# Rebalanced tail of the second GNN layer: PReLU epilogue split over the scalar and vector engines, reordered layernorm statistics, new column split for the last first-phase step

A Trainium2 kernel in raw Bass, reviewed for correctness before it was run.

## The reference

~~~python
import numpy as np
import jax
import jax.numpy as jnp
def _softmax(x, axis=-1):
    return jax.nn.softmax(x, axis=axis)
def _gelu(x):
    return jax.nn.gelu(x, approximate=True)
def _silu(x):
    return jax.nn.silu(x)
def _sigmoid(x):
    return jax.nn.sigmoid(x)
def _layernorm(x, axis=-1, eps=1e-05):
    m = jnp.mean(x, axis=axis, keepdims=True)
    v = jnp.var(x, axis=axis, keepdims=True)
    return (x - m) / jnp.sqrt(v + eps)
def _scatter_add(tgt, idx, src, axis=0):
    return tgt.at[idx].add(src)
def _segment_sum(src, seg, n):
    return jax.ops.segment_sum(src, seg, n)
kernel_name = 'mk_gnn_preln_d2_gnn_r8_896af3'
def setup_inputs(seed: int=0):
    np.random.seed(seed)
    _w = jnp.asarray
    def _rec_inputs():
        import jax
        import jax.numpy as jnp
        _gk = jax.random.key(seed)
        x = -8.776e-05 + 1 * jax.random.normal(jax.random.fold_in(_gk, 1), (1250, 512), jnp.float32)
        _s = jax.random.randint(jax.random.fold_in(_gk, 2), (20000,), 0, 1250, jnp.int32)
        _d = jax.random.randint(jax.random.fold_in(_gk, 3), (20000,), 0, 1250, jnp.int32)
        _loop = jnp.arange(1250, dtype=jnp.int32)
        src = jnp.concatenate([_s, _d, _loop])
        dst = jnp.concatenate([_d, _s, _loop])
        _o = jnp.argsort(dst, stable=True)
        src = src[_o]
        dst = dst[_o]
        edge_weight = jax.random.uniform(jax.random.fold_in(_gk, 13), (41250,), jnp.float32, 0.0, 0.999998)
        return (x, src, dst, edge_weight)
    x, src, dst, edge_weight = _rec_inputs()
    def _L0_gnn_setup():
        import jax, jax.numpy as jnp
        import numpy as np
        N_NODES = 1250
        N_EDGES = 20000
        D_FEAT = 512
        OUT_CH = 512
        key = jax.random.key(seed)
        k1, k2, k3, k4 = jax.random.split(key, 4)
        x = jax.random.normal(k1, (N_NODES, D_FEAT), dtype=jnp.float32)
        edge_index = jax.random.randint(k2, (N_EDGES, 2), 0, N_NODES, dtype=jnp.int64)
        W = jax.random.normal(k3, (OUT_CH, 2 * D_FEAT), dtype=jnp.float32) / np.sqrt(2 * D_FEAT)
        b = jax.random.normal(k4, (OUT_CH,), dtype=jnp.float32) * 0.01
        return {'x': x, 'edge_index': edge_index, 'num_local_nodes': N_NODES, 'W': W, 'b': b}
    _L0_gnn_all = _L0_gnn_setup()
    _L0_gnn_in = {k: v for k, v in _L0_gnn_all.items() if k in ('W', 'b')}
    del _L0_gnn_all
    def _L1_gnn_setup():
        import jax, jax.numpy as jnp
        import numpy as np
        N_NODES = 12500
        N_EDGES = 50000
        IN_FT = 512
        OUT_FT = 512
        key = jax.random.key(seed)
        k_feat, k_ei, k_ew, k_w, k_a = jax.random.split(key, 5)
        feat = jax.random.normal(k_feat, (N_NODES, IN_FT), dtype=jnp.float32)
        edge_index = jax.random.randint(k_ei, (2, N_EDGES), 0, N_NODES, dtype=jnp.int64)
        edge_weight = jax.random.uniform(k_ew, (N_EDGES,), dtype=jnp.float32)
        bound = float(np.sqrt(6.0 / (IN_FT + OUT_FT)))
        W = jax.random.uniform(k_w, (OUT_FT, IN_FT), dtype=jnp.float32, minval=-bound, maxval=bound)
        alpha = jnp.array(0.25, dtype=jnp.float32)
        return {'feat': feat, 'edge_index': edge_index, 'edge_weight': edge_weight, 'num_nodes': N_NODES, 'W': W, 'alpha': alpha}
    _L1_gnn_all = _L1_gnn_setup()
    _L1_gnn_in = {k: v for k, v in _L1_gnn_all.items() if k in ('W', 'alpha')}
    del _L1_gnn_all
    return {'x': x, 'src': src, 'dst': dst, 'edge_weight': edge_weight, 'L0_gnn_W': _L0_gnn_in['W'], 'L0_gnn_b': _L0_gnn_in['b'], 'L1_gnn_W': _L1_gnn_in['W'], 'L1_gnn_alpha': _L1_gnn_in['alpha']}
def reference(x, src, dst, edge_weight, L0_gnn_W, L0_gnn_b, L1_gnn_W, L1_gnn_alpha):
    import jax
    import jax.numpy as jnp
    def _L0_gnn_ref(x, edge_index, num_local_nodes, W, b):
        import jax, jax.numpy as jnp
        import numpy as np
        N_NODES = 1250
        N_EDGES = 20000
        D_FEAT = 512
        OUT_CH = 512
        src = edge_index[:, 0]
        tgt = edge_index[:, 1]
        x_i = x[src]
        x_j = x[tgt]
        x_ij = jnp.concatenate([x_i, x_j], axis=1)
        m_ij = jax.nn.relu(x_ij @ W.T + b)
        out = jax.ops.segment_sum(m_ij, src, num_segments=num_local_nodes)
        return out
    def _L1_gnn_ref(feat, edge_index, edge_weight, num_nodes, W, alpha):
        import jax, jax.numpy as jnp
        import numpy as np
        N_NODES = 12500
        N_EDGES = 50000
        IN_FT = 512
        OUT_FT = 512
        h = jnp.einsum('ni,oi->no', feat, W)
        row, col = (edge_index[0], edge_index[1])
        msgs = h[row] * edge_weight[:, None]
        out = jax.ops.segment_sum(msgs, col, num_segments=num_nodes)
        return jnp.where(out >= 0, out, alpha * out)
    edge_index = jnp.stack([src, dst])
    edge_index_t = jnp.stack([src, dst], axis=1)
    h = jnp.maximum(_layernorm(x, axis=-1), 0.0)
    x = x + _L0_gnn_ref(h, edge_index_t, 1250, L0_gnn_W, L0_gnn_b)
    h = jnp.maximum(_layernorm(x, axis=-1), 0.0)
    x = x + _L1_gnn_ref(h, edge_index, edge_weight, 1250, L1_gnn_W, L1_gnn_alpha)
    return x
_drawn_inputs = setup_inputs
def setup_inputs(seed=0):
    import zlib
    import numpy as np
    out = dict(_drawn_inputs(seed))
    spreads = {}
    factors = {'L0_gnn_b': 3.811}
    for name, (base, spread) in spreads.items():
        noise = np.random.default_rng([zlib.crc32(name.encode()), seed]).standard_normal(out[name].shape)
        drawn = base * np.exp(spread * noise) if base else spread * noise
        out[name] = jnp.asarray(drawn.astype(out[name].dtype))
    for name, factor in factors.items():
        out[name] = (out[name] * factor).astype(out[name].dtype)
    return out
~~~

## The kernel before

This version passed the check below.

Parts that the change does not touch are left out, as marked.

~~~python
from contextlib import ExitStack
import concourse.bass as bass
from concourse import mybir
ALU = mybir.AluOpType
ACT = mybir.ActivationFunctionType
AX = mybir.AxisListType
F32 = mybir.dt.float32
F32R = mybir.dt.float32r
BF16 = mybir.dt.bfloat16
F16 = mybir.dt.float16
I32 = mybir.dt.int32
P = 128
N = 1250
D = 512
E = 41250
BN = 125
NBLK = N // BN
NBKT = NBLK * NBLK
EROWS = 125
ECOLS = E // EROWS
TILE = 128
GRP = 4
PAIR = 2
MAXT = (E + (TILE - 1) * NBKT) // TILE + NBLK * (PAIR - 1)
NGRP = -(-MAXT // GRP)
NT = NGRP * GRP
FIELDS = 2
COUNT_COLS = 15
NCOUNT = ECOLS // COUNT_COLS
ACT_COUNT = 8
DVE_COUNT = NCOUNT - ACT_COUNT
CCOL = 15
DMA_COLS = 10
PE_COLS = CCOL - DMA_COLS
COLS_BETWEEN = (range(0, 2), range(2, 4), range(4, 6), range(6, 8), range(8, 10))
COLS_BETWEEN_LAST = (range(0, 1), range(1, 2), range(2, 3), range(3, 4), range(4, 10))
PIECES = 5
RING = 5
NEXT = 3
NCHUNK = ECOLS // CCOL
UNROLL = 4
KC = D // P
OHW = BN + 1
MAGIC = 12582912.0
EPS = 1e-5
IN_RANGE = "the offsets come from counts of started blocks and buckets, 1 to 10 or 100 by construction"
assert EROWS * ECOLS == E and NCOUNT * COUNT_COLS == ECOLS and NCHUNK * CCOL == ECOLS and NCHUNK == 2 * (NBLK + 1) and (NGRP - 4) % UNROLL == 0
def build(nc, x, src, dst, edge_weight, w0, b0, w1, alpha, out):
    table_dram = nc.dram_tensor("edge_table", [P * NT, FIELDS], F32).ap()
    with ExitStack() as top:
        def sb(name, shape, dt, scope=top, side="left"):
            return scope.enter_context(nc.sbuf_tensor(name, shape, dt, side=side))
        def sem(name):
            return top.enter_context(nc.semaphore(name))
        S = sb("S", [P, NBLK, D], F32)
        ident = sb("ident", [P, P], F32)
        iota = sb("iota", [P, NT], F32)
        local_s = sb("local_s", [P, NT], F32)
        local_d = sb("local_d", [P, NT], F32)
        weight_h = sb("weight_h", [P, NT], F32R)
        weight_l = sb("weight_l", [P, NT], F32)
        expand_at = sb("expand_at", [1, NGRP, 2 * GRP], I32)
        gather_at = sb("gather_at", [1, NGRP, 2 * GRP], I32)
        ident_b = sb("ident_b", [P, P], BF16)
        alpha_t = sb("alpha_t", [P, 1], F32)
        minus_no = sb("minus_no", [P, 1], F32)
        eps_t = sb("eps_t", [P, 1], F32)
        neg_mean = sb("neg_mean", [P, NBLK], F32)
        rstd = sb("rstd", [P, NBLK], F32)
        shift = sb("shift", [P, NBLK], F32)
        scope_ab = ExitStack()
        a_hi = sb("a_hi", [BN, NBLK * D], F32R, scope_ab, "right")
        a_lo = sb("a_lo", [BN, NBLK * D], F32R, scope_ab, "right")
        b_hi = sb("b_hi", [BN, NBLK * D], F32R, scope_ab, "right")
        b_lo = sb("b_lo", [BN, NBLK * D], F32R, scope_ab, "right")
        with ExitStack() as scope:
# ... lines 77 to 118 left out
            bkt_small = sb1("bkt_small", [NBKT, 8], F32)
            w_in = sb1("w_in", [P, KC, 2 * D], F32)
            w0T = sb1("w0T", [P, 2 * KC, D], F32)
            apart = [w0T.rearrange("p c d -> p (c d)")[0:EROWS, k * 3 * D:k * 3 * D + COUNT_COLS * NBKT]
                     .rearrange("p (c b) -> p c b", c=COUNT_COLS) for k in range(2)]
            bias_row = sb1("bias_row", [1, D], F32)
            n_bkt, t1, t2, t3, src_start, col_base, dst_coef, all_one = (bkt_small[:, i:i + 1] for i in range(8))
            h1 = sb1("h1", [BN, D], F32)
            h1T = sb1("h1T", [P, KC, BN], F32)
            gate = sb1("gate", [P, 2], F32)
            sums = sb1("sums", [BN, 3, NBLK], F32)
            psum = scope.enter_context(nc.psum_tensor("psum1", [P, 8, 512], F32))
# ... lines 131 to 185 left out
            with nc.Block() as block:
                @block.sync
                def _(sp):
# ... lines 189 to 193 left out
                    sp.dma_start(bias_row[:], b0.rearrange("(a d) -> a d", a=1)).then_inc(small_in, 16)
                    sp.dma_start(alpha_t[:], alpha.rearrange("(a d) -> a d", a=1).to_broadcast([P, 1])).then_inc(small_in, 16)
                    sp.wait_ge(cleared, 1)
                    sp.dma_start(table_dram.rearrange("(p t) f -> p (t f)", p=P),
# ... lines 198 to 205 left out
                def _(pool):
# ... lines 207 to 229 left out
                    def own(ins):
                        steps[0] += 1
                        ins.then_inc(pool_own, 1)
                        pool.wait_ge(pool_own, steps[0])
                    own(pool.tensor_scalar(blk_b[:], blk_a[:], -float(BN), 1.0, ALU.mult, ALU.add))
                    own(pool.tensor_tensor(blk_b[:], blk_b[:], node_f[:], ALU.add))
                    own(pool.tensor_copy(pieces[:, :, 0], blk_b[:, 0, :]))
                    own(pool.tensor_scalar(pieces[:, :, 1], blk_b[:, 1, :], float(TILE), None, ALU.mult))
                    own(pool.tensor_tensor(payload[:, :, 0], pieces[:, :, 0], pieces[:, :, 1], ALU.add))
                    pool.wait_ge(weight_in, 16)
# ... lines 240 to 246 left out
                    pool.memset(all_one, 1.0).then_inc(payload_done, 1)
                    own(pool.tensor_scalar(t1, n_bkt, -(NBLK - 1) / 2, 1.0 / NBLK, ALU.add, ALU.mult))
                    own(pool.tensor_scalar(t2, t1, MAGIC, None, ALU.add))
                    own(pool.tensor_scalar(t3, t2, -MAGIC, -float(NBLK), ALU.add, ALU.mult))
                    own(pool.tensor_tensor(t1, n_bkt, t3, ALU.add))
                    own(pool.tensor_scalar(t2, t1, -1.0, 1.0, ALU.mult, ALU.add))
                    own(pool.tensor_scalar(src_start, t2, 0.0, None, ALU.max))
                    pool.tensor_scalar(dst_coef, src_start, -float(NBLK), 1.0, ALU.mult, ALU.add).then_inc(table_coef, 1)
                    pool.wait_ge(cleared_dram, 16)
                    with pool.Fori(0, NCHUNK // 2) as it:
                        for k in range(2):
# ... lines 258 to 260 left out
                            for c in range(DMA_COLS):
                                pool.indirect_dma_start(
                                    table_dram[:, :], bass.IndirectOffsetOnAxis(ap=stage_row[k][:, c:c + 1], axis=0),
                                    stage_pay[k][:, c, :], None).then_inc(scattered[k], 16)
                    pool.wait_ge(weights_ready, 1)
                    own(pool.tensor_copy(weight_h[:], weight_all))
                    pool.tensor_tensor(weight_l[:], weight_all, weight_h[:].bitcast(F32), ALU.subtract)
                @block.vector
                def _(dve):
# ... lines 270 to 278 left out
                    own(dve.tensor_copy(node_f[:, 1, :], dst_i[:]))
                    own(dve.tensor_scalar(blk_a[:], node_f[:], -(BN - 1) / 2, 1.0 / BN, ALU.add, ALU.mult))
                    own(dve.tensor_scalar(blk_b[:], blk_a[:], MAGIC, None, ALU.add))
                    own(dve.tensor_scalar(blk_a[:], blk_b[:], -MAGIC, None, ALU.add))
                    dve.scalar_tensor_tensor(out=bucket[:], in0=blk_a[:, 0, :], scalar=float(NBLK),
                                             in1=blk_a[:, 1, :], op0=ALU.mult, op1=ALU.add).then_inc(bucket_ready, 1)
                    dve.wait_ge(bucket_ready, 1)
                    dve.wait_ge(consts, 1)
# ... lines 287 to 296 left out
                    dve.wait_ge(totals, 1)
                    own(dve.tensor_scalar(zt[:], total_ps, (TILE - 1) / 2, 1.0 / TILE, ALU.add, ALU.mult))
                    own(dve.tensor_scalar(tiles_to[:], zt[:], MAGIC, None, ALU.add))
                    own(dve.tensor_scalar(tiles_of[:], tiles_to[:], -MAGIC, None, ALU.add))
                    in_blk, pair_a, pair_b, pair_to, start = (blk_small[:, k, :] for k in range(5))
                    own(dve.tensor_reduce(in_blk, tiles_of.rearrange("p (s d) -> p s d", s=NBLK), AX.X, ALU.add))
                    own(dve.tensor_scalar(pair_a, in_blk, (PAIR - 1) / 2, 1.0 / PAIR, ALU.add, ALU.mult))
                    own(dve.tensor_scalar(pair_b, pair_a, MAGIC, None, ALU.add))
                    own(dve.tensor_scalar(pair_a, pair_b, -MAGIC, None, ALU.add))
                    own(dve.tensor_tensor_scan(pair_to, ones_row[:, 0:NBLK], pair_a, 0.0, ALU.mult, ALU.add))
                    own(dve.tensor_tensor(pair_b, pair_to, pair_a, ALU.subtract))
                    own(dve.tensor_tensor_scan(tiles_to[:], ones_row[:], tiles_of[:], 0.0, ALU.mult, ALU.add))
                    own(dve.tensor_tensor(zt[:], tiles_to[:], tiles_of[:], ALU.subtract))
                    first_of_blk = zt.rearrange("p (s d) -> p s d", s=NBLK)[:, :, 0]
                    own(dve.scalar_tensor_tensor(out=start, in0=pair_b, scalar=float(PAIR), in1=first_of_blk,
                                                 op0=ALU.mult, op1=ALU.subtract))
                    own(dve.tensor_tensor(tile_base.rearrange("p (s d) -> p s d", s=NBLK),
                                          zt.rearrange("p (s d) -> p s d", s=NBLK),
                                          start.unsqueeze(2).to_broadcast([EROWS, NBLK, NBLK]), ALU.add))
                    dve.scalar_tensor_tensor(out=slot_next[0][:], in0=tile_base[:], scalar=float(TILE), in1=above_ps,
                                             op0=ALU.mult, op1=ALU.add).then_inc(slot_step, 1)
                    def hot_column(m, k, i, first):
                        r = (k * PE_COLS + i) % RING
# ... lines 320 to 325 left out
                    def slots_of_chunk(it, k, first=False, behind=True):
# ... lines 327 to 347 left out
                        if not (first and k == 0):
                            dve.wait_ge(staged, m * 2)
                        dve.tensor_scalar(whole, slot[k][:], -(TILE - 1) / 2, 1.0 / TILE, ALU.add, ALU.mult).then_inc(slot_math, 1)
                        dve.wait_ge(slot_math, m * 4 + 1)
                        dve.tensor_scalar(shifted, whole, MAGIC, None, ALU.add).then_inc(slot_math, 1)
                        dve.wait_ge(slot_math, m * 4 + 2)
                        dve.tensor_scalar(tile_no[k][:], shifted, -MAGIC, None, ALU.add).then_inc(slot_math, 1)
                        dve.wait_ge(slot_math, m * 4 + 3)
                        dve.scalar_tensor_tensor(out=lane[k][:], in0=tile_no[k][:], scalar=-float(TILE), in1=slot[k][:],
                                                 op0=ALU.mult, op1=ALU.add).then_inc(slot_math, 1)
                        if first and k == 0:
                            dve.wait_ge(payload_done, 1)
# ... lines 360 to 363 left out
                        dve.scalar_tensor_tensor(out=stage_row[k][:], in0=lane[k][:, 0:DMA_COLS], scalar=float(NT),
                                                 in1=tile_no[k][:, 0:DMA_COLS], op0=ALU.mult, op1=ALU.add).then_inc(staged, 1)
                        cols = pieces[:, k * CCOL + DMA_COLS:(k + 1) * CCOL, :] if first else \
                            pieces[:, bass.ds(m * CCOL + DMA_COLS, PE_COLS), :]
# ... lines 368 to 371 left out
                    dve.wait_ge(base_out, 1)
                    dve.tensor_scalar(started[:], iota[0:NBKT, :], col_base, None, ALU.is_ge).then_inc(started_ready, 1)
                    dve.wait_ge(std_ready, 1)
                    dve.reciprocal(rstd[0:BN, :], sums[:, 2, :]).then_inc(rstd_ready, 1)
                    dve.wait_ge(rstd_ready, 1)
                    dve.tensor_tensor(shift[0:BN, :], neg_mean[0:BN, :], rstd[0:BN, :], ALU.mult).then_inc(rstd_ready, 1)
                    slots_of_chunk(0, 1, first=True)
                    with dve.Fori(1, NCHUNK // 2) as it:
# ... lines 380 to 394 left out
                def _(pe):
# ... lines 396 to 421 left out
                    pe.wait_ge(table_coef, 1)
                    pe.wait_ge(tr_out, 2 * KC)
                    pe.matmul(psum[0:1, 1, 0:NT], dst_coef, started[:], start=True, stop=True)
                    pe.matmul(psum[0:1, 4, 0:NT // PAIR], src_start, started[:, 0:NT:PAIR], start=True, stop=True)
# ... lines 426 to 444 left out
                    def step(it, cols=COLS_BETWEEN):
                        b = it - 1
                        pe.wait_ge(tr_out, b + 2 * KC)
                        pe.wait_ge(h_ready, b + 1)
                        for c in range(KC):
                            mm = pe.transpose(psum[:, 4, c * BN:(c + 1) * BN], h1[:, c * P:(c + 1) * P], ident[0:BN, 0:BN])
                        mm.then_inc(tr_ready, 1)
                        place(it, cols[0])
                        pe.wait_ge(tr_out, b + 2 * KC + 1)
                        product(b, 0)
                        place(it, cols[1])
# ... lines 456 to 470 left out
                def _(act):
# ... lines 472 to 474 left out
                    for c in range(ACT_COUNT):
# ... lines 476 to 480 left out
                        act.activation(onehot_act[c % 2], apart[c % 2], ACT.Relu, bias=1.0,
                                       scale=-1.0).then_inc(hot_act_ready, 1)
                    act.wait_ge(x_in, 16)
                    steps = 1
# ... lines 485 to 498 left out
                    act.activation(sums[:, 2, :], sums[:, 1, :], ACT.Sqrt, bias=eps_t[0:BN, :],
                                   scale=1.0 / D).then_inc(std_ready, 1)
                    for i in range(2 * KC):
                        act.wait_ge(tr_ready, i + 1)
# ... lines 503 to 513 left out
                    def step(it, cols=COLS_BETWEEN):
                        b = it - 1
                        act.wait_ge(tr_ready, b + 2 * KC)
                        act.activation(h1[:], S.rearrange("p b d -> p (b d)")[0:BN, bass.ds(b * D, D)], ACT.Relu,
                                       bias=shift[0:BN, bass.ds(b, 1)], scale=rstd[0:BN, bass.ds(b, 1)]).then_inc(h_ready, 1)
                        pieces_of(it, cols[0])
                        act.wait_ge(tr_ready, b + 2 * KC + 1)
                        act.copy(h1T[:], psum[:, 4, 0:KC * BN].rearrange("p (c n) -> p c n", c=KC)).then_inc(tr_out, 1)
                        pieces_of(it, cols[1])
                        act.wait_ge(ab_ps, b * 2 + 1)
# ... lines 524 to 534 left out
                    act.activation(expand_at[:, :, 0:GRP], psum[0:1, 1, 0:NT].rearrange("p (g j) -> p g j", j=GRP),
                                   ACT.Copy, bias=float((NBLK - 1) * D), scale=float(D))
                    act.activation(gather_at[:, :, 0:GRP], psum[0:1, 5, 0:NT].rearrange("p (g j) -> p g j", j=GRP),
                                   ACT.Copy, bias=-float(BN), scale=float(BN))
                    for at in (expand_at, gather_at):
                        ins = act.activation(at[:, :, GRP:GRP + 2],
                                             psum[0:1, 4, 0:NT // PAIR].rearrange("p (g h) -> p g h", h=2),
                                             ACT.Copy, bias=-float(D), scale=float(D))
                    ins.then_inc(tables_out, 1)
                    act.wait_ge(rstd_ready, 2)
                    with act.Fori(1, NBLK) as it:
                        step(it)
                    step(NBLK, COLS_BETWEEN_LAST)
        scope_m, scope = ExitStack(), ExitStack()
        M = sb("M", [BN, NBKT, BN], F32, scope_m)
# ... lines 550 to 560 left out
        edge_ps = [psum_scope.enter_context(nc.psum_tensor(f"edge_ps{k}", [P, D], F32)) for k in range(GRP)]
        spread_ps = psum_scope.enter_context(nc.psum_tensor("spread_ps", [BN, GRP * P], F32))
        node_ps = [psum_scope.enter_context(nc.psum_tensor(f"node_ps{k}", [BN, D], F32)) for k in range(2)]
        m_ps = psum_scope.enter_context(nc.psum_tensor("m_ps", [BN, GRP, P], F32))
# ... lines 565 to 579 left out
        with nc.Block() as block:
            @block.gpsimd
            def _(pool):
                def group(g, k, first=False):
                    pool.wait_ge(hots_d, g + 1)
                    if not first:
                        pool.wait_ge(m_ready, g)
                    for f, part in enumerate((weight_h[:].bitcast(F32), weight_l)):
                        pool.tensor_tensor(hot_w[:, f], hot_d[k][:],
                                           part[:, bass.ds(g * GRP, GRP)].unsqueeze(2).to_broadcast([P, GRP, OHW]),
                                           ALU.mult).then_inc(hots_w, 1)
                group(0, 0, first=True)
                pool.memset(M[:], 0.0).then_inc(m_clear, 1)
# ... lines 593 to 597 left out
            def _(pe):
# ... lines 599 to 622 left out
                def group(g, k, at, first=False, second=False, last=False, load_next=False):
                    at_next = None
                    for j in range(GRP):
                        a_rows = bass.ds(at[GRP + j // PAIR], D)
# ... lines 627 to 650 left out
                    return at_next
                for f, local in enumerate((local_d, local_s)):
                    for j in range(GRP):
                        mm = pe.transpose(edge_ps[f][0:NGRP, j * P:(j + 1) * P], local[:, j:NT:GRP], ident[:])
# ... lines 655 to 672 left out
            def _(act):
# ... lines 674 to 676 left out
                def one_hot_of(n, hot):
                    act.wait_ge(squared, n)
                    act.activation(hot[:], square[:], ACT.Relu, bias=1.0, scale=-1.0).then_inc(turned, 1)
                def group(g, k, last=False):
                    for j in range(GRP):
                        act.wait_ge(edge_ready, g * GRP + j + 1)
                        act.activation(msg_hi[j][:], edge_ps[j][:], ACT.Relu).then_inc(hi_ready, 1)
                        if not last:
                            if j == 0:
# ... lines 686 to 691 left out
                            if j == 2:
                                one_hot_of(g * 2 + 4, turned_s[1 - k])
                for f, row in enumerate((row_d, row_s)):
                    act.wait_ge(rows_ps, f + 1)
                    act.copy(row[:], edge_ps[f][0:NGRP, :]).then_inc(rows_out, 1)
# ... lines 697 to 709 left out
            def _(dve):
# ... lines 711 to 735 left out
                def group(g, k, first=False, second=False, last=False):
                    for j in range(GRP):
# ... lines 738 to 740 left out
                        dve.scalar_tensor_tensor(out=msg_lo[j][:], in0=edge_ps[j][:], scalar=0.0,
                                                 in1=msg_hi[j][:].bitcast(F32), op0=ALU.max,
                                                 op1=ALU.subtract).then_inc(lo_ready, 1)
                        if j == 0 and not last:
# ... lines 745 to 749 left out
                        if j == 2:
                            if not first:
                                add_weights(g - 1, 0, before, first=second)
                            if not last:
                                make_hots(hot_s[1 - k], local_s, g + 1)
                            if not first:
                                add_weights(g - 1, 1, before)
                        if j == 3:
                            if not first:
                                add_weights(g - 1, 2, before)
                            add_sums(g, 0, offsets(g, GRP, 1)[0], first=first)
                            if not first:
                                add_weights(g - 1, 3, before)
                make_hots(hot_d[0], local_d, 0).then_inc(hots_d, 1)
                make_hots(hot_s[0], local_s, 0)
                group(0, 0, first=True)
                group(1, 1, second=True)
                with dve.Fori(0, (NGRP - 4) // UNROLL) as it:
                    for i in range(UNROLL):
                        group(it * UNROLL + 2 + i, i % 2)
                group(NGRP - 2, 0)
                group(NGRP - 1, 1, last=True)
                before = offsets(NGRP - 1, 0, GRP + 2)
                add_sums(NGRP - 1, 1, before[GRP + 1])
                for j in range(GRP):
                    add_weights(NGRP - 1, j, before)
        psum_scope.close()
        scope.close()
        scope_ab.close()
        with ExitStack() as tail:
            def sb3(name, shape, dt):
                return sb(name, shape, dt, tail, "right")
            G = [sb3(f"G_{part}", [BN, NBLK, D], F32R) for part in ("hi", "lo")]
            w1_in = sb3("w1_in", [P, KC, D], F32)
            w1T = [sb3(f"w1T_{part}", [P, KC, D], F32R) for part in ("hi", "lo")]
            h2 = [sb3(f"h2_{k}", [BN, D], F32) for k in range(2)]
            h2T = [[sb3(f"h2T_{part}{k}", [P, KC, BN + 1], F32R) for part in ("hi", "lo")] for k in range(2)]
            M_d = [[sb3(f"M_{part}{k}", [BN, NBLK, BN + 1], F32R) for part in ("hi", "lo")] for k in range(2)]
            result = [sb3(f"result{k}", [BN, D], F32) for k in range(2)]
            neg_part = sb3("neg_part", [BN, D], F32)
            stats = sb3("stats", [BN, NBLK, nc.vector.BN_STATS_DIM], F32)
            mv = sb3("mv", [BN, NBLK, nc.vector.BN_AGGR_DIM], F32)
            std = sb3("std", [BN, NBLK], F32)
            psum = tail.enter_context(nc.psum_tensor("psum3", [P, 8, 512], F32))
            w1_loaded = sem("w1_loaded")
            stats_own = sem("stats_own")
            var_ready = sem("var_ready")
            std3 = sem("std3")
            rstd3 = sem("rstd3")
            h2_ready = sem("h2_ready")
            w1_ps = sem("w1_ps")
            w1_hi = sem("w1_hi")
            w1_lo = sem("w1_lo")
            h2_ps = sem("h2_ps")
            h2_hi = sem("h2_hi")
            h2_lo = sem("h2_lo")
            g_ps = sem("g_ps")
            g_hi = sem("g_hi")
            g_lo = sem("g_lo")
            m_hi = sem("m_hi")
            m_lo = sem("m_lo")
            out_ps = sem("out_ps")
            out_step = sem("out_step")
            out_ready = sem("out_ready")
            stored = [sem("stored0"), sem("stored1")]
            BATCHES = ((0, 2), (2, NBLK))
            W1_BANKS = (0, 1, 6, 7)
            def blocks_of_m(d):
                return M[:].rearrange("p (s d) n -> p s d n", d=NBLK)[:, :, d, :]
            with nc.Block() as block:
                @block.sync
                def _(sp):
                    sp.dma_start(w1_in[:], w1.rearrange("(o p) i -> p o i", p=P)).then_inc(w1_loaded, 16)
                    for b in range(NBLK):
                        sp.wait_ge(out_ready, b + 1)
                        sp.dma_start(out[b * BN:(b + 1) * BN, :], result[b % 2][:]).then_inc(stored[b % 2], 16)
                    for k in range(2):
                        sp.wait_ge(stored[k], 16 * (NBLK // 2))
                @block.vector
                def _(dve):
                    def rest(b):
                        lo, hi = BATCHES[b]
                        dve.wait_ge(std3, b + 1)
                        dve.reciprocal(rstd[0:BN, lo:hi], std[:, lo:hi]).then_inc(rstd3, 1)
                        dve.wait_ge(rstd3, 2 * b + 1)
                        dve.scalar_tensor_tensor(out=shift[0:BN, lo:hi], in0=mv[:, lo:hi, 0], scalar=-1.0,
                                                 in1=rstd[0:BN, lo:hi], op0=ALU.mult, op1=ALU.mult).then_inc(rstd3, 1)
                    def low_of(out, value, high, done):
                        dve.tensor_tensor(out, value, high.bitcast(F32), ALU.subtract).then_inc(done, 1)
                    def low_of_h2(b):
                        dve.wait_ge(h2_hi, b + 1)
                        low_of(h2T[b % 2][1][:, :, 0:BN], psum[:, 2 + b % 2, 0:KC * BN].rearrange("p (c n) -> p c n", c=KC),
                               h2T[b % 2][0][:, :, 0:BN], h2_lo)
                    def low_of_w1(i):
                        dve.wait_ge(w1_hi, i + 1)
                        low_of(w1T[1][:, i, :], psum[:, W1_BANKS[i], :], w1T[0][:, i, :], w1_lo)
                    for b, (lo, hi) in enumerate(BATCHES):
                        for n in range(lo, hi):
                            dve.bn_stats(stats[:, n, :], S[0:BN, n, :]).then_inc(stats_own, 1)
                            if n == 3:
                                rest(0)
                        for n in range(lo, hi):
                            dve.wait_ge(stats_own, n + 1)
                            dve.bn_aggr(mv[:, n, :], stats[:, n, :]).then_inc(var_ready, 1)
                    for b in range(2):
                        low_of_h2(b)
                    for i in range(KC):
                        low_of_w1(i)
                    rest(1)
                    def low_of_m(d):
                        dve.wait_ge(m_hi, d + 1)
                        if d >= 2:
                            dve.wait_ge(out_ps, d - 1)
                        low_of(M_d[d % 2][1][:, :, 0:BN], blocks_of_m(d), M_d[d % 2][0][:, :, 0:BN], m_lo)
                    for b in range(NBLK):
                        if b >= 2:
                            dve.wait_ge(g_ps, b - 1)
                            low_of_h2(b)
                        if b >= 1:
                            dve.wait_ge(g_hi, b)
                            low_of(G[1][:, b - 1, :], psum[0:BN, 4 + (b - 1) % 2, :], G[0][:, b - 1, :], g_lo)
                    low_of_m(0)
                    dve.wait_ge(g_hi, NBLK)
                    low_of(G[1][:, NBLK - 1, :], psum[0:BN, 4 + (NBLK - 1) % 2, :], G[0][:, NBLK - 1, :], g_lo)
                    low_of_m(1)
                    for b in range(NBLK):
                        o = psum[0:BN, (6 + b) % 8, :]
                        res = result[b % 2]
                        dve.wait_ge(out_ps, b + 1)
                        if b + 2 < NBLK:
                            low_of_m(b + 2)
                        if b >= 2:
                            dve.wait_ge(stored[b % 2], 16 * (b // 2))
                        if b >= 1:
                            dve.wait_ge(out_ready, b)
                        dve.tensor_scalar(neg_part[:], o, 0.0, alpha_t[0:BN, :], ALU.min, ALU.mult).then_inc(out_step, 1)
                        dve.wait_ge(out_step, 2 * b + 1)
                        dve.scalar_tensor_tensor(out=res[:], in0=o, scalar=0.0, in1=neg_part[:], op0=ALU.max,
                                                 op1=ALU.add).then_inc(out_step, 1)
                        dve.wait_ge(out_step, 2 * b + 2)
                        dve.tensor_tensor(res[:], res[:], S[0:BN, b, :], ALU.add).then_inc(out_ready, 1)
                @block.scalar
                def _(act):
                    def deviation(b):
                        lo, hi = BATCHES[b]
                        act.wait_ge(var_ready, hi)
                        act.activation(std[:, lo:hi], mv[:, lo:hi, 1], ACT.Sqrt, bias=eps_t[0:BN, :]).then_inc(std3, 1)
                    def normal(b):
                        act.activation(h2[b % 2][:], S[0:BN, b, :], ACT.Relu, bias=shift[0:BN, b:b + 1],
                                       scale=rstd[0:BN, b:b + 1]).then_inc(h2_ready, 1)
                    def high_of_m(d):
                        act.copy(M_d[d % 2][0][:, :, 0:BN], blocks_of_m(d)).then_inc(m_hi, 1)
                    def high_of_h2(b):
                        act.wait_ge(h2_ps, b + 1)
                        act.copy(h2T[b % 2][0][:, :, 0:BN],
                                 psum[:, 2 + b % 2, 0:KC * BN].rearrange("p (c n) -> p c n", c=KC)).then_inc(h2_hi, 1)
                    deviation(0)
                    act.wait_ge(rstd3, 2)
                    normal(0)
                    normal(1)
                    high_of_h2(0)
                    high_of_h2(1)
                    for i in range(KC):
                        act.wait_ge(w1_ps, i + 1)
                        act.copy(w1T[0][:, i, :], psum[:, W1_BANKS[i], :]).then_inc(w1_hi, 1)
                    deviation(1)
                    act.wait_ge(rstd3, 4)
                    for b in range(NBLK):
                        if b >= 2:
                            act.wait_ge(g_ps, b - 1)
                            high_of_h2(b)
                        if b + 2 < NBLK:
                            normal(b + 2)
                        if b >= 1:
                            act.wait_ge(g_ps, b)
                            act.copy(G[0][:, b - 1, :], psum[0:BN, 4 + (b - 1) % 2, :]).then_inc(g_hi, 1)
                    high_of_m(0)
                    act.wait_ge(g_ps, NBLK)
                    act.copy(G[0][:, NBLK - 1, :], psum[0:BN, 4 + (NBLK - 1) % 2, :]).then_inc(g_hi, 1)
                    high_of_m(1)
                    for d in range(2, NBLK):
                        act.wait_ge(out_ps, d - 1)
                        high_of_m(d)
                @block.tensor
                def _(pe):
                    def product(ps, stationary, moving, first, last):
                        pe.matmul(ps, stationary[0], moving[0], start=first, stop=False)
                        pe.matmul(ps, stationary[1], moving[0], start=False, stop=False)
                        return pe.matmul(ps, stationary[0], moving[1], start=False, stop=last)
                    def turn(b):
                        pe.wait_ge(h2_ready, b + 1)
                        if b >= 2:
                            pe.wait_ge(h2_lo, b - 1)
                        for c in range(KC):
                            mm = pe.transpose(psum[:, 2 + b % 2, c * BN:(c + 1) * BN], h2[b % 2][:, c * P:(c + 1) * P],
                                              ident[0:BN, 0:BN])
                        mm.then_inc(h2_ps, 1)
                    turn(0)
                    turn(1)
                    pe.wait_ge(w1_loaded, 16)
                    for i in range(KC):
                        for o in range(KC):
                            mm = pe.transpose(psum[:, W1_BANKS[i], o * P:(o + 1) * P], w1_in[:, o, i * P:(i + 1) * P], ident[:])
                        mm.then_inc(w1_ps, 1)
                    pe.wait_ge(w1_lo, KC)
                    for b in range(NBLK):
                        if b >= 1 and b + 1 < NBLK:
                            turn(b + 1)
                        pe.wait_ge(h2_lo, b + 1)
                        if b >= 2:
                            pe.wait_ge(g_lo, b - 1)
                        for c in range(KC):
                            mm = product(psum[0:BN, 4 + b % 2, :], [part[:, c, 0:BN] for part in h2T[b % 2]],
                                         [part[:, c, :] for part in w1T], c == 0, c == KC - 1)
                        mm.then_inc(g_ps, 1)
                    for d in range(NBLK):
                        pe.wait_ge(m_lo, d + 1)
                        if d >= 8:
                            pe.wait_ge(out_step, 2 * (d - 8) + 2)
                        for s in range(NBLK):
                            if d == 0:
                                pe.wait_ge(g_lo, s + 1)
                            mm = product(psum[0:BN, (6 + d) % 8, :], [part[:, s, 0:BN] for part in M_d[d % 2]],
                                         [part[:, s, :] for part in G], s == 0, s == NBLK - 1)
                        mm.then_inc(out_ps, 1)
        scope_m.close()
_INS = ['x', 'src', 'dst', 'edge_weight', 'L0_gnn_W', 'L0_gnn_b', 'L1_gnn_W', 'L1_gnn_alpha']
def kernel(**inputs):
    import numpy as _np
    import concourse.bacc as _bacc
    from concourse import mybir as _mybir
    from concourse.bass_utils import run_bass_kernel_spmd as _run
    nc = _bacc.Bacc("TRN2", target_bir_lowering=False, num_devices=1)
    arrays, args = {}, []
    for name in _INS:
        a = _np.ascontiguousarray(inputs[name])
        arrays[f"in_{name}_dram"] = a
        args.append(nc.dram_tensor(f"in_{name}_dram", a.shape, _mybir.dt.from_np(a.dtype), kind="ExternalInput").ap())
    out = nc.dram_tensor("out_dram", (N, D), F32, kind="ExternalOutput").ap()
    build(nc, *args, out)
    r = _run(nc, [arrays], core_ids=[0])
    return r.results[0]["out_dram"]
~~~

## The change

The output epilogue of the second layer is shared between two engines. The scalar engine computes relu(-o) from PSUM into a double-buffered `below`, and the vector engine forms max(o, 0) + S and then adds -alpha times `below`, which removes one vector pass per block. The layernorm statistics and the low halves of h2 and W1 are interleaved so that the tensor engine gets its first operands sooner and the second batch's standard deviation is computed between the W1 copies. The last step of the first phase spreads its ten table columns more evenly between the matrix products.

~~~diff
--- before.py
+++ after.py
@@ -32,9 +32,9 @@
 CCOL = 15
 DMA_COLS = 10
 PE_COLS = CCOL - DMA_COLS
 COLS_BETWEEN = (range(0, 2), range(2, 4), range(4, 6), range(6, 8), range(8, 10))
-COLS_BETWEEN_LAST = (range(0, 1), range(1, 2), range(2, 3), range(3, 4), range(4, 10))
+COLS_BETWEEN_LAST = (range(0, 1), range(1, 3), range(3, 5), range(5, 7), range(7, 10))
 PIECES = 5
 RING = 5
 NEXT = 3
 NCHUNK = ECOLS // CCOL
@@ -785,9 +785,10 @@
             h2 = [sb3(f"h2_{k}", [BN, D], F32) for k in range(2)]
             h2T = [[sb3(f"h2T_{part}{k}", [P, KC, BN + 1], F32R) for part in ("hi", "lo")] for k in range(2)]
             M_d = [[sb3(f"M_{part}{k}", [BN, NBLK, BN + 1], F32R) for part in ("hi", "lo")] for k in range(2)]
             result = [sb3(f"result{k}", [BN, D], F32) for k in range(2)]
-            neg_part = sb3("neg_part", [BN, D], F32)
+            below = [sb3(f"below{k}", [BN, D], F32) for k in range(2)]
+            minus_alpha = sb3("minus_alpha", [BN, 1], F32)
             stats = sb3("stats", [BN, NBLK, nc.vector.BN_STATS_DIM], F32)
             mv = sb3("mv", [BN, NBLK, nc.vector.BN_AGGR_DIM], F32)
             std = sb3("std", [BN, NBLK], F32)
             psum = tail.enter_context(nc.psum_tensor("psum3", [P, 8, 512], F32))
@@ -808,9 +809,11 @@
             g_lo = sem("g_lo")
             m_hi = sem("m_hi")
             m_lo = sem("m_lo")
             out_ps = sem("out_ps")
-            out_step = sem("out_step")
+            out_above = sem("out_above")
+            out_below = sem("out_below")
+            alpha_ready = sem("alpha_ready")
             out_ready = sem("out_ready")
             stored = [sem("stored0"), sem("stored1")]
             BATCHES = ((0, 2), (2, NBLK))
             W1_BANKS = (0, 1, 6, 7)
@@ -842,21 +845,31 @@
                                h2T[b % 2][0][:, :, 0:BN], h2_lo)
                     def low_of_w1(i):
                         dve.wait_ge(w1_hi, i + 1)
                         low_of(w1T[1][:, i, :], psum[:, W1_BANKS[i], :], w1T[0][:, i, :], w1_lo)
-                    for b, (lo, hi) in enumerate(BATCHES):
-                        for n in range(lo, hi):
+                    dve.tensor_scalar(minus_alpha[:], alpha_t[0:BN, :], -1.0, None, ALU.mult).then_inc(alpha_ready, 1)
+                    dve.wait_ge(alpha_ready, 1)
+                    def sums_of(blocks):
+                        for n in blocks:
                             dve.bn_stats(stats[:, n, :], S[0:BN, n, :]).then_inc(stats_own, 1)
-                            if n == 3:
-                                rest(0)
-                        for n in range(lo, hi):
+                    def moments_of(blocks):
+                        for n in blocks:
                             dve.wait_ge(stats_own, n + 1)
                             dve.bn_aggr(mv[:, n, :], stats[:, n, :]).then_inc(var_ready, 1)
-                    for b in range(2):
-                        low_of_h2(b)
-                    for i in range(KC):
-                        low_of_w1(i)
+                    sums_of(range(0, 2))
+                    moments_of(range(0, 2))
+                    sums_of(range(2, 4))
+                    rest(0)
+                    sums_of(range(4, 8))
+                    low_of_h2(0)
+                    low_of_h2(1)
+                    sums_of(range(8, NBLK))
+                    moments_of(range(2, NBLK))
+                    low_of_w1(0)
+                    low_of_w1(1)
                     rest(1)
+                    low_of_w1(2)
+                    low_of_w1(3)
                     def low_of_m(d):
                         dve.wait_ge(m_hi, d + 1)
                         if d >= 2:
                             dve.wait_ge(out_ps, d - 1)
@@ -875,20 +888,19 @@
                     for b in range(NBLK):
                         o = psum[0:BN, (6 + b) % 8, :]
                         res = result[b % 2]
                         dve.wait_ge(out_ps, b + 1)
+                        if b >= 2:
+                            dve.wait_ge(stored[b % 2], 16 * (b // 2))
+                            dve.wait_ge(out_ready, b - 1)
+                        dve.wait_ge(out_below, b + 1)
+                        dve.scalar_tensor_tensor(out=res[:], in0=o, scalar=0.0, in1=S[0:BN, b, :], op0=ALU.max,
+                                                 op1=ALU.add).then_inc(out_above, 1)
+                        dve.wait_ge(out_above, b + 1)
+                        dve.scalar_tensor_tensor(out=res[:], in0=below[b % 2][:], scalar=minus_alpha[:], in1=res[:],
+                                                 op0=ALU.mult, op1=ALU.add).then_inc(out_ready, 1)
                         if b + 2 < NBLK:
                             low_of_m(b + 2)
-                        if b >= 2:
-                            dve.wait_ge(stored[b % 2], 16 * (b // 2))
-                        if b >= 1:
-                            dve.wait_ge(out_ready, b)
-                        dve.tensor_scalar(neg_part[:], o, 0.0, alpha_t[0:BN, :], ALU.min, ALU.mult).then_inc(out_step, 1)
-                        dve.wait_ge(out_step, 2 * b + 1)
-                        dve.scalar_tensor_tensor(out=res[:], in0=o, scalar=0.0, in1=neg_part[:], op0=ALU.max,
-                                                 op1=ALU.add).then_inc(out_step, 1)
-                        dve.wait_ge(out_step, 2 * b + 2)
-                        dve.tensor_tensor(res[:], res[:], S[0:BN, b, :], ALU.add).then_inc(out_ready, 1)
                 @block.scalar
                 def _(act):
                     def deviation(b):
                         lo, hi = BATCHES[b]
@@ -909,11 +921,12 @@
                     normal(1)
                     high_of_h2(0)
                     high_of_h2(1)
                     for i in range(KC):
+                        if i == 2:
+                            deviation(1)
                         act.wait_ge(w1_ps, i + 1)
                         act.copy(w1T[0][:, i, :], psum[:, W1_BANKS[i], :]).then_inc(w1_hi, 1)
-                    deviation(1)
                     act.wait_ge(rstd3, 4)
                     for b in range(NBLK):
                         if b >= 2:
                             act.wait_ge(g_ps, b - 1)
@@ -926,11 +939,16 @@
                     high_of_m(0)
                     act.wait_ge(g_ps, NBLK)
                     act.copy(G[0][:, NBLK - 1, :], psum[0:BN, 4 + (NBLK - 1) % 2, :]).then_inc(g_hi, 1)
                     high_of_m(1)
-                    for d in range(2, NBLK):
-                        act.wait_ge(out_ps, d - 1)
-                        high_of_m(d)
+                    for d in range(NBLK):
+                        if d >= 2:
+                            act.wait_ge(out_ready, d - 1)
+                        act.wait_ge(out_ps, d + 1)
+                        act.activation(below[d % 2][:], psum[0:BN, (6 + d) % 8, :], ACT.Relu,
+                                       scale=-1.0).then_inc(out_below, 1)
+                        if d + 2 < NBLK:
+                            high_of_m(d + 2)
                 @block.tensor
                 def _(pe):
                     def product(ps, stationary, moving, first, last):
                         pe.matmul(ps, stationary[0], moving[0], start=first, stop=False)
@@ -964,9 +982,10 @@
                         mm.then_inc(g_ps, 1)
                     for d in range(NBLK):
                         pe.wait_ge(m_lo, d + 1)
                         if d >= 8:
-                            pe.wait_ge(out_step, 2 * (d - 8) + 2)
+                            pe.wait_ge(out_above, d - 7)
+                            pe.wait_ge(out_below, d - 7)
                         for s in range(NBLK):
                             if d == 0:
                                 pe.wait_ge(g_lo, s + 1)
                             mm = product(psum[0:BN, (6 + d) % 8, :], [part[:, s, 0:BN] for part in M_d[d % 2]],
~~~

## The check

The check is the build for the chip, then a run in the instruction-level simulator with its race detector on. The run must end, and the outputs must be finite and agree with the reference within bounds. The ways it can end:

A. it passes
B. a data race: two accesses to the same memory (SBUF, PSUM or DRAM) that nothing orders, a PSUM bank conflict among them
C. a semaphore race: a wait that different increments can meet, or an increment or clear that is not ordered with a wait and can change what the wait sees
D. deadlock or hang: instructions wait on each other for ever, whether the build finds the cycle, the simulator stops, or the run times out
E. NaN or inf turns up in an output or on the way
F. wrong values: finite, but they differ from the reference by more than the check allows
G. a read of memory that was never written or still holds another tile's data, or an access out of bounds
H. the build refuses the kernel: no space, an operand or instruction that the hardware rules do not allow, or a check of the builder such as low-precision accumulation
I. the chip stops the program with an error

## The review, before the run

**Epilogue numerics.** `below` is Relu(-o), which equals -min(o, 0). Multiplied by `minus_alpha` it gives alpha·min(o, 0). Adding max(o, 0) + S gives the reference PReLU plus residual. Only the rounding order changes.

**Output PSUM banks, (6+d)%8.**
- PE increments `out_ps`. ACT waits for `out_ps >= d + 1`, reads, and increments `out_below`.
- DVE waits for `out_below >= b + 1` before its own read, so the two reads of one bank never overlap.
- The bank is written again only at d = 8 and 9. PE then waits for `out_above` and `out_below` at `d - 7`, that is 1 and 2, which are blocks 0 and 1 read by both engines.
- First use after earlier tenants is covered. Banks 6, 7, 0 and 1 are covered by `w1_lo >= KC`, banks 2 and 3 by `h2_lo` up to 10, and banks 4 and 5 by `g_lo` up to 10 during d = 0.

**`below[d % 2]`.** ACT rewrites it at d after `out_ready >= d - 1`. Block d-2 brings that semaphore to d-1 with the very instruction that reads `below`. The DVE read follows `out_below >= b + 1`.

**`result`.**
- The first write waits for `stored[b % 2] >= 16 * (b // 2)`.
- The in-place second operation waits for `out_above >= b + 1`.
- The store waits for `out_ready`, and each increment has a single producer engine.

**`M_d`.**
- ACT runs `high_of_m(d + 2)` after `out_ps >= d + 1`. PE has then read the old halves, and DVE's `low_of_m(d)` finished before that, through `m_lo`.
- `low_of_m(b + 2)` waits for `m_hi >= b + 3` and `out_ps >= b + 1`.

**Deadlock in the epilogue.** PE at d needs `m_lo >= d + 1`. For d >= 2, DVE produces it after block d-2. Block d-2 needs ACT's `below` of d-2, and that needs only `out_ps >= d - 1` and `out_ready >= d - 3`. Every dependency points to an earlier block. `low_of_m(0)` and `low_of_m(1)` precede the loop.

**Statistics.**
- `sums_of` covers 0–1, 2–3, 4–7 and 8–9, so `stats_own` reaches 10 in order. `moments_of` brings `var_ready` to 2 and then 10.
- `rest(0)` needs `std3` 1, which needs `var_ready` 2.
- `low_of_h2(0)` and `low_of_h2(1)` need `h2_hi`, which ACT reaches after `rstd3 >= 2`, already supplied.
- ACT's `deviation(1)` sits after two W1 copies. It needs `var_ready` 10, and DVE reaches that without needing any `w1_hi`.
- DVE's `low_of_w1(0)` and `low_of_w1(1)` need only those two copies. `rest(1)` then finds `std3` 2, brings `rstd3` to 4, and `low_of_w1(2)` and `low_of_w1(3)` follow. There is no cycle.
- The `mv`, `std` and `rstd` ranges of the two batches are disjoint.

**`minus_alpha`.** It is written once and followed by `dve.wait_ge(alpha_ready, 1)`, so its later use as a pointer scalar is not stale. `alpha_t` was loaded in the first block, and the old tail also read it with no wait of its own.

**Build rules.**
- All SBUF operands start at partition 0. Each DVE instruction has at most one PSUM input, and no engine other than ACT, DVE and PE touches PSUM.
- Space: the left side holds about 87 KB per partition, with `M` 50,000 bytes and `S` 20,480. The tail's right side holds about 106 KB after the 2 KB growth. The sum, about 193,000 bytes, is under the roughly 208 KiB that the Trainium skill's SBUF page gives as usable.
- No use of `out_step` or `neg_part` remains.

**`COLS_BETWEEN_LAST`.** This place deserves the least trust, because the bodies of `place` and `pieces_of` are not shown.
- The new ranges still cover columns 0–9 once and in order.
- The boundaries 1, 3, 5, 7 lie between the loop's 2, 4, 6, 8 and the old last step's 1, 2, 3, 4. Each pairwise order of a column and a product therefore already occurred in one of two working schedules.
- The visible parts of PE and ACT use the same split: ACT's segment s waits only on PE work that precedes PE's segment s. A ring of five is at most reused against columns placed earlier.
- DVE's visible loop `Fori(1, NCHUNK // 2)` runs it = 1..10, so its last trip is the ordinary one.
- A new cycle would need a hidden dependence on the segment itself, and no visible line suggests one.

Chances: A 0.91, B 0.02, C 0.01, D 0.025, E 0.005, F 0.01, G 0.005, H 0.01, I 0.005.

Forecast: A

## The result

The version passed the check.

## An earlier try

An earlier version of this change failed with a data race:

~~~text
PsumBankConflict: PSUM bank conflict (core 0): DVE READ(psum3) and the earlier Activation READ(psum3) both use PSUM bank 6, partitions 0-31, and nothing orders them: the earlier instruction is Activation instruction #1568 and engine DVE is only synchronized with Activation instructions through #1567. Two engines may not access one 2048-byte PSUM bank within the same 32-partition quadrant at the same time, reads included and whether or not their bytes overlap (here partitions 0-124 on Activation and 0-124 on DVE): the bank is one single-ported RAM per partition and the hardware does not arbitrate. On trn2 the NEFF runs to completion and NRT reports TRAINIUM_NC_ERROR_TYPE_PSUM_COLLISION (NRT_EXEC_COMPLETED_WITH_ERR, code 1004), a colliding read can return corrupted data and a colliding Activation or DVE write is mostly dropped; measured for every pairing of a PE write, an Activation read or write and a DVE read or write in one block, clean across quadrants and across banks. Order the two with a semaphore wait, or put them on different banks. (neuron-cc's scheduler fences such pairs, in a pass concourse does not run; Tile serializes the accesses to each PSUM bank.)
[cut]
~~~

From that version to this one:

~~~diff
--- before.py
+++ after.py
@@ -883,29 +883,29 @@
                             low_of(G[1][:, b - 1, :], psum[0:BN, 4 + (b - 1) % 2, :], G[0][:, b - 1, :], g_lo)
                     low_of_m(0)
                     dve.wait_ge(g_hi, NBLK)
                     low_of(G[1][:, NBLK - 1, :], psum[0:BN, 4 + (NBLK - 1) % 2, :], G[0][:, NBLK - 1, :], g_lo)
                     low_of_m(1)
                     for b in range(NBLK):
                         o = psum[0:BN, (6 + b) % 8, :]
                         res = result[b % 2]
                         dve.wait_ge(out_ps, b + 1)
-                        if b + 2 < NBLK:
-                            low_of_m(b + 2)
                         if b >= 2:
                             dve.wait_ge(stored[b % 2], 16 * (b // 2))
                             dve.wait_ge(out_ready, b - 1)
+                        dve.wait_ge(out_below, b + 1)
                         dve.scalar_tensor_tensor(out=res[:], in0=o, scalar=0.0, in1=S[0:BN, b, :], op0=ALU.max,
                                                  op1=ALU.add).then_inc(out_above, 1)
                         dve.wait_ge(out_above, b + 1)
-                        dve.wait_ge(out_below, b + 1)
                         dve.scalar_tensor_tensor(out=res[:], in0=below[b % 2][:], scalar=minus_alpha[:], in1=res[:],
                                                  op0=ALU.mult, op1=ALU.add).then_inc(out_ready, 1)
+                        if b + 2 < NBLK:
+                            low_of_m(b + 2)
                 @block.scalar
                 def _(act):
                     def deviation(b):
                         lo, hi = BATCHES[b]
                         act.wait_ge(var_ready, hi)
                         act.activation(std[:, lo:hi], mv[:, lo:hi, 1], ACT.Sqrt, bias=eps_t[0:BN, :]).then_inc(std3, 1)
                     def normal(b):
                         act.activation(h2[b % 2][:], S[0:BN, b, :], ACT.Relu, bias=shift[0:BN, b:b + 1],
                                        scale=rstd[0:BN, b:b + 1]).then_inc(h2_ready, 1)
@@ -935,25 +935,25 @@
                             normal(b + 2)
                         if b >= 1:
                             act.wait_ge(g_ps, b)
                             act.copy(G[0][:, b - 1, :], psum[0:BN, 4 + (b - 1) % 2, :]).then_inc(g_hi, 1)
                     high_of_m(0)
                     act.wait_ge(g_ps, NBLK)
                     act.copy(G[0][:, NBLK - 1, :], psum[0:BN, 4 + (NBLK - 1) % 2, :]).then_inc(g_hi, 1)
                     high_of_m(1)
                     for d in range(NBLK):
+                        if d >= 2:
+                            act.wait_ge(out_ready, d - 1)
                         act.wait_ge(out_ps, d + 1)
+                        act.activation(below[d % 2][:], psum[0:BN, (6 + d) % 8, :], ACT.Relu,
+                                       scale=-1.0).then_inc(out_below, 1)
                         if d + 2 < NBLK:
                             high_of_m(d + 2)
-                        if d >= 2:
-                            act.wait_ge(out_ready, d - 1)
-                        act.activation(below[d % 2][:], psum[0:BN, (6 + d) % 8, :], ACT.Relu,
-                                       scale=-1.0).then_inc(out_below, 1)
                 @block.tensor
                 def _(pe):
                     def product(ps, stationary, moving, first, last):
                         pe.matmul(ps, stationary[0], moving[0], start=first, stop=False)
                         pe.matmul(ps, stationary[1], moving[0], start=False, stop=False)
                         return pe.matmul(ps, stationary[0], moving[1], start=False, stop=last)
                     def turn(b):
                         pe.wait_ge(h2_ready, b + 1)
                         if b >= 2:
~~~

## Why

**One PSUM bank with two readers.** Both engines now read block b of the result from `psum[0:BN, (6 + b) % 8, :]`: ACT for `below`, DVE for `max(o, 0) + S`. Both are released by the same PE increment of `out_ps`, which orders each of them after the matmuls but not against each other.

The earlier try decides this place. There, DVE waited for `out_ps`, read the bank, and only afterwards executed `dve.wait_ge(out_below, b + 1)`. That wait protected `below` but came too late for the bank. The simulator stopped with "DVE READ(psum3) and the earlier Activation READ(psum3) both use PSUM bank 6". Bank 6 is the bank of blocks 0 and 8, and the message does not say which block it was.

In this version the wait stands before the first `scalar_tensor_tensor`, so ACT always reads a bank first. Overlap remains possible, because while DVE reads block b, ACT may read block b+1 in a different bank.

The fix also moved `high_of_m(d + 2)` behind the activation and `low_of_m(b + 2)` behind the epilogue. By reading, the moved wait alone orders the two reads. No run separates the three moves.

**Reuse of the banks.** With eight banks and ten blocks, only d = 8 and d = 9 return to a result bank. PE then waits for `out_above` and `out_below` at `d - 7`, that is 1 and 2, so both readers of blocks 0 and 1 are done. Keeping only the `out_above` wait would still be ordered, since that increment follows DVE's `out_below` wait (not run). By reading, keeping only `out_below` would be ordered too: PE first waits for `m_lo` at d+1, and DVE supplies that with `low_of_m(d)`, which it issues after its epilogue of block d-2, long after its read of block d-8 (not run).

**`below`.** ACT rewrites `below[d % 2]` after `act.wait_ge(out_ready, d - 1)`. Block d-2 raises `out_ready` to d-1 with the very instruction that reads that buffer. A wait one lower would leave only the indirect path from that read through DVE's later `low_of_m(d)`, `m_lo` and `out_ps`, which rests on the vector queue finishing its instructions in order (not run).

**`result`.** DVE writes `res` and then reads it in place. `dve.wait_ge(out_above, b + 1)` separates the two. The VectorE page of the Trainium skill says that two consecutive vector instructions without a semaphore can give a stale read. `minus_alpha` is also written and later read by DVE; `alpha_ready` orders the two, and many vector instructions stand between them as well. From block 2 on, `stored` reaches `16 * (b // 2)` before the buffer is written again.

**The `M_d` halves.** `high_of_m(d + 2)` runs after `out_ps >= d + 1`. By then PE has finished with both halves of block d, and DVE's `low_of_m(d)` came before that through `m_lo`.

**Statistics.** In DVE order, `moments_of(range(2, NBLK))` raises `var_ready` to 10 before `low_of_w1(0)` and `rest(1)`. In ACT order, `deviation(1)` needs that 10 and follows W1 copies 0 and 1, which are all that `low_of_w1(0)` and `low_of_w1(1)` need. `rest(1)` therefore finds `std3` at 2. Had `rest(1)` stood before those moments, DVE would wait for ACT's `deviation(1)`, which waits for increments later in DVE's own queue: a deadlock (not run).

**Numerics.** `Relu(-o)` times `-alpha` is `alpha·min(o, 0)`, so only the order of the additions differs from before.

**Not settled.** The bodies of `place` and `pieces_of` and any wait on `small_in` for `alpha_t` are in lines left out. The pass shows that the new column ranges and the earlier read of `alpha_t` hold, but not which line makes them hold.

## On a chip

The pass leaves open whether the float32r products and the scalar engine's `Relu` agree with the reference as closely on the chip, and whether the rebalancing saves time; nothing shown settles either. That the bank reads stay apart on a chip rests on the code, where each increment is attached to the reading instruction itself, and on the Trainium skill's PSUM page, which says that such increments fire on completion.

## The review in hindsight

The review was right, and the step that decided it was its second item on the output PSUM banks: "DVE waits for `out_below >= b + 1` before its own read, so the two reads of one bank never overlap." That is the exact point on which the earlier try failed. The review treated two reads as a possible conflict and checked where the wait stands relative to the read.

The bank reuse at d = 8 and 9 and the placement of `deviation(1)` and `rest(1)` were also worked out with real counts.

One argument is weaker than its conclusion. For `alpha_t` the review said that "the old tail also read it with no wait of its own". The new read comes at the start of the tail's vector queue, earlier than the old one, so the old pass does not by itself cover it. The run showed no fault there.

## What to carry to other kernels

When work on a PSUM result is split over two engines, treat the two reads of the bank as a conflict and look for a semaphore wait before the second engine's read. A shared wait on the matmul does not order the readers, and a wait placed after the read protects only what comes later. When the bank is reused, make the matmul wait until every reader is done. When statistics are moved between queues, list each engine's order and check that no wait depends on an increment that comes later in its own queue.
